# A change to a kernel

A Trainium2 kernel in raw Bass. Each change is traced through the code before it is run; then its result is given, and at the end why.

## The inputs

The reference program's inputs, by name, type and shape:

~~~text
L0_attn_x: float32 [2, 1024, 128]
L0_attn_Wq: float32 [128, 128]
L0_attn_bq: float32 [128]
L0_attn_Wk: float32 [128, 128]
L0_attn_bk: float32 [128]
L0_attn_Wv: float32 [128, 128]
L0_attn_bv: float32 [128]
L0_attn_Wo: float32 [128, 128]
L0_attn_bo: float32 [128]
L0_ffn_router_w: float32 [128, 8]
L0_ffn_router_b: float32 [8]
L0_ffn_expert_up: float32 [8, 512, 128]
L0_ffn_expert_down: float32 [8, 128, 512]
L1_attn_norm_w: float32 [128]
L1_attn_x_proj_w: float32 [136, 128]
L1_attn_dt_proj_w: float32 [128, 8]
L1_attn_dt_proj_b: float32 [128]
L1_attn_A_log: float32 [128, 64]
L1_attn_D: float32 [128]
L1_attn_out_proj_w: float32 [128, 128]
L1_ffn_w_router: float32 [128, 8]
L1_ffn_b_router: float32 [8]
L1_ffn_w1: float32 [8, 128, 256]
L1_ffn_b1: float32 [8, 256]
L1_ffn_w2: float32 [8, 256, 128]
L1_ffn_b2: float32 [8, 128]
~~~

## The kernel

This version passes the check below. Parts that the changes do not touch are left out, as marked.

~~~python
from contextlib import ExitStack
import numpy as np
import concourse.bass as bass
from concourse import mybir
ACT = mybir.ActivationFunctionType
ALU = mybir.AluOpType
AX = mybir.AxisListType
F32 = mybir.dt.float32
F32R = mybir.dt.float32r
BF16 = mybir.dt.bfloat16
I32 = mybir.dt.int32
U32 = mybir.dt.uint32
P = 128
D = 128
B, S = 2, 1024
T = B * S
NT = T // P
TB = 512
NTB = T // TB
# ... lines 20 to 26 left out
HR = 64
HP = P // HR
# ... lines 29 to 33 left out
ST_ = S // P
SCALE = HD ** -0.5
MASKED = -1e30
STATE = 64
RANK = 8
CHUNK = 64
RMS_EPS = 1e-6
NM = S // CHUNK
NSTEP = CHUNK
TU = 4
TC = 8
NC = NSTEP // TC
NUN = NSTEP // TU
W = NM * D
HALF = W // 2
RG = 4
KR = 12
RUNS = ((0, 3), (3, 2), (5, 1))
DG = 10
NDG = -(-D // DG)
DBK = 512 // (NM * TU)
BKU = D // DBK
NPART = 3
YP = 2
TI = 4
NI = NSTEP // TI
# ... lines 60 to 84 left out
def build(nc, t_in, scratch, out):
    with ExitStack() as ctx:
# ... lines 87 to 117 left out
        xpw = sb("xpw", [P, RANK + 2 * STATE])
        xpb = sb("xpb", [P, 3 * STATE])
# ... lines 120 to 124 left out
        alog = sb("alog", [P, STATE])
        apart = sb("apart", [P, NPART, STATE], BF16)
# ... lines 127 to 153 left out
        arena = sb("arena", [P, ARENA])
# ... lines 155 to 157 left out
            assert top[0] <= ARENA, top[0]
            return arena[:, top[0] - n:top[0]]
        def at(a0, n):
            assert a0 + n <= ARENA
            return arena[:, a0:a0 + n]
        wup = at(GW0, E * F0).rearrange("p (e f) -> p e f", e=E)
        wdn = at(GW0 + E * F0, E * F0).rearrange("p (e c d) -> p e c d", e=E, d=D)
        stage_f = at(SIDE0, 4096)
        table = at(SIDE0 + 4096, ST_ * D)
        cos, sin = [table[:, n * ST_ * D // 2:(n + 1) * ST_ * D // 2].rearrange("p (i f) -> p i f", i=ST_) for n in range(2)]
        maskf = at(SIDE0 + 4096 + ST_ * D, 2 * P).rearrange("p (a b) -> p a b", a=2)
        kept = SIDE0
        gxt = [at(a0, NTG * D).rearrange("p (i d) -> p i d", d=D) for a0 in (2 * S, 19072)]
        gyg = [at(a0, TOP * HT * D).rearrange("p (k i d) -> p k i d", k=TOP, d=D) for a0 in (SIDE0, 19072 + NTG * D)]
        ghT = at(SIDE0 + 2048, 2 * F0).rearrange("p (a f) -> p a f", a=2)
# ... lines 173 to 178 stand in the diff
        yt = xt
        yg = at(16128, B * HT * D).rearrange("p (b i d) -> p b i d", b=B, d=D)
        hT = at(18176, 2 * F1).rearrange("p (a c n) -> p a c n", a=2, c=F1 // P)
        hrow = at(SIDE0 + 3328, 2 * F1).rearrange("p (a f) -> p a f", a=2)
        xsT = at(SIDE0 + 3840, 2 * P).rearrange("p (a n) -> p a n", a=2)
        up1s = [at(a0, E * F1).rearrange("p (e f) -> p e f", e=E) for a0 in (24320, 4096)]
        dn1s = [at(a0 + E * F1, E * F1).rearrange("p (e c d) -> p e c d", e=E, c=F1 // P) for a0 in (24320, 4096)]
        top[0] = 0
        kzf = carve(2 * T)
        qzf = carve(2 * T)
        qkf = carve(NT * 2 * D)
        qk = qkf.rearrange("p (i c d) -> p i c d", c=2, d=D)
        probT = qkf.rearrange("p (s h q) -> p s h q", s=2, h=HG)
        vflat = carve(T + P)
        vall = vflat[:, 0:T].rearrange("p (i d) -> p i d", d=D)
# ... lines 194 to 210 left out
        czf = carve(2 * TU * NM * 32)
        cz = czf.rearrange("p (s j n) -> p s j n", s=2, j=4)
        aw = carve(D * P // 2).bitcast(BF16).rearrange("p (d n) -> p d n", n=P)
        dts0 = carve(NDG * NM * TC // 2)
# ... lines 215 to 220 left out
        usf = [stage_b[:, n * TI * 4 * D:(n + 1) * TI * 4 * D] for n in (0, 2)]
        bsf = [stage_b[:, n * TI * 4 * P:(n + 1) * TI * 4 * P] for n in (1, 3)]
        us = [f.rearrange("p (t m d) -> p t m d", m=4, d=D) for f in usf]
        bs = [f.rearrange("p (t m n) -> p t m n", m=4, n=P) for f in bsf]
        dts1 = xn[:].rearrange("p i d -> p (i d)")[:, 0:NDG * NM * TC // 2]
        dts = [f.bitcast(BF16).rearrange("p (g n) -> p g n", g=NDG) for f in (dts0, dts1)]
# ... lines 227 to 231 left out
        uparts, bparts = [decayf[1][:, n * NPART * T // 2:(n + 1) * NPART * T // 2].bitcast(BF16).rearrange(
            "p (a n) -> p a n", a=NPART) for n in range(2)]
        dtparts = arena[:, top[0] - 2 * W:top[0] - 2 * W + NPART * T // 2].bitcast(BF16).rearrange(
            "p (k a b n) -> p k a b n", k=NC, a=NPART, b=B)
# ... lines 236 to 246 left out
        apart_step = sem("apart_step")
        alog_exp = sem("alog_exp")
        aw_in = sem("aw_in")
        stored = sem("stored")
        u_out = sem("u_out")
        dt0_out = sem("dt0_out")
        b_out = sem("b_out")
        dt_out = sem("dt_out")
        u_in = [sem("u_in0"), sem("u_in1")]
        b_in = [sem("b_in0"), sem("b_in1")]
        dt_in = [sem("dt_in0"), sem("dt_in1")]
# ... lines 258 to 341 left out
        AT = {k: sem(f"att_{k}") for k in (
            "qkv_done", "qkv_copied", "qkv_taken", "rotated",
            "causal_ready", "pads_ready", "parts", "unit_split", "v_placed", "q_turned0", "q_turned1", "k_turned0", "k_turned1", "returned",
# ... lines 345 to 347 left out
        SC = {k: sem(f"scan_{k}") for k in (
            "rms_ready", "rms_std", "xr_ready", "xr_turned", "xrT_ready", "xn_turned", "xd_ready",
            "zeroed", "lo_done", "loT_ready", "dt_done", "bc_done", "b_rest", "cT_ready", "z_added", "z_ready",
# ... lines 351 to 395 left out
        after = [gelus[1]]
# ... lines 397 to 431 left out
        def _(sp):
# ... lines 433 to 440 left out
            def clear(b):
                for i0, i1 in ((0, 8), (8, 16), (16, NTG)):
                    sp.dma_start(scratch[f"xs{b}"][i0 * P:i1 * P, :].rearrange("(i p) d -> p i d", p=P),
                                 zeros[:, 0:i1 - i0, :]).then_inc(rows_clear[b], 16)
            sp.dma_start(x[:, HT:NT, :], x_dram[:, HT:NT, :]).then_inc(x_in, 16)
            sp.wait_ge(pool_step, 1)
            clear(0)
            for ex in range(0, E, 2):
                sp.dma_start(wup[:, ex:ex + 2], t_in["up0"][:, ex:ex + 2]).then_inc(weights_in, 16)
                sp.dma_start(wdn[:, ex:ex + 2], t_in["dn0"][:, ex:ex + 2]).then_inc(weights_in, 16)
            def gelu_fetch(m, b):
                sp.wait_ge(grows_moved[b], GMOVE * (2 * m + 1))
                if m == 1 and b == 0:
                    sp.wait_ge(AT["max_done"], NSB * NU)
                    sp.wait_ge(AT["st_done"], 2 * NST * (NU - 1))
                if m == 1 and b == 1:
                    sp.wait_ge(AT["proj_added"], NTB)
# ... lines 458 to 463 stand in the diff
                    sp.dma_start(scratch[f"ys{b}"][i0 * P:i1 * P, :].rearrange("(i p) d -> p i d", p=P), gxt[b][:, i0:i1, :]
# ... lines 465 to 470 stand in the diff
            sp.dma_start(rb[1][:], t_in["rb1"].partition_broadcast(P)).then_inc(later_in, 16)
            for dst, name in ((wqkv, "wqkv"), (wo, "wo"), (cos, "cos"), (sin, "sin"), (maskf, "masks")):
                sp.dma_start(dst[:], t_in[name]).then_inc(later_in, 16)
            for n, name in enumerate(("bq", "bk", "bv")):
                sp.dma_start(bqkv[:, n * D:(n + 1) * D], t_in[name].partition_broadcast(P)).then_inc(later_in, 16)
            sp.dma_start(bo[:], t_in["bo"].partition_broadcast(P)).then_inc(later_in, 16)
            for dst, name in ((xpw, "xpw"), (xpb, "xpb"), (dtw, "dtw"), (dtb, "dtb"), (dskip, "dskip"), (opw, "opw"),
                              (alog, "a_log")):
                sp.dma_start(dst[:], t_in[name]).then_inc(later_in, 16)
            sp.dma_start(nw[:], t_in["norm_w"].partition_broadcast(P)).then_inc(later_in, 16)
            gelu_put(0, 0, GSTORES[0:1])
            gelu_fetch(0, 1)
            gelu_put(0, 0, GSTORES[1:])
            gelu_put(0, 1, GSTORES)
            for v in range(NU):
                sp.wait_ge(AT["unit_split"], 2 * v + 2)
                if v >= 2:
                    sp.wait_ge(AT["s_done"], NSB * (v - 1))
                if v >= 3:
                    sp.wait_ge(AT["st_done"], 2 * NST * (v - 2))
# ... lines 491 to 496 stand in the diff
                sp.dma_start(dst, t_in[name]).then_inc(relu_weights_in, 16)
            gelu_put(1, 0, GSTORES[0:2])
            gelu_fetch(1, 1)
            gelu_put(1, 0, GSTORES[2:])
            gelu_put(1, 1, GSTORES)
            def relu_tiles(st):
                m = st["half"] // B
                def fetch(b):
                    sp.wait_ge(rows_moved[b], MOVE * (2 * m + 1))
                    for g, (i0, i1) in enumerate(LOADS):
                        sp.dma_start(xt[:, b, i0:i1, :], scratch[f"xs{b}"][i0 * P:i1 * P, :].rearrange("(i p) d -> p i d", p=P)
                                     ).then_inc(xt_in[b][g], 16)
                def put(b, stores):
                    for i0, i1 in stores:
                        sp.wait_ge(RT["y_copied"], (st["half"] + b) * NTL + i1)
                        sp.dma_start(scratch[f"ys{b}"][i0 * P:i1 * P, :].rearrange("(i p) d -> p i d", p=P), yt[:, b, i0:i1, :]
                                     ).then_inc(ys_in[b], 16)
                fetch(0)
# ... lines 515 to 520 stand in the diff
                    put(0, STORES[2:])
# ... lines 522 to 585 stand in the diff
                    sp.wait_ge(SC["in_done"], 3 * TI * (k - 1))
                    fetch_inputs(k)
                    if k % 2 == 0 and k // 2 + 1 < NC:
                        sp.wait_ge(SC["spread_done"], 2 * BKU * (k // 2))
                        fetch_dt(k // 2 + 1)
                sp.wait_ge(SC["in_done"], 3 * NSTEP)
                sp.wait_ge(SC["spread_done"], NUN * BKU)
                for dst, name in ((up1s[1], "up1"), (dn1s[1], "dn1")):
                    sp.dma_start(dst, t_in[name]).then_inc(relu_weights_in, 16)
                sp.wait_ge(SC["yT_ready"], NUN)
                relu_tiles(relus[1])
            for b in range(B):
                sp.wait_ge(RT["added"], (relus[-1]["half"] + b + 1) * HT)
                sp.dma_start(out.rearrange("(i p) d -> p i d", p=P)[:, b * HT:(b + 1) * HT, :], x[:, b * HT:(b + 1) * HT, :]
                             ).then_inc(stored, 16)
            sp.wait_ge(stored, 16 * (5 + B))
        xn_flat = xn[:].rearrange("p i d -> p (i d)")
        def xn_at(st, g):
            return g * TB if st["kind"] in ("scan", 0, 1) else 0
        def task_tensor(e, st, what, g):
            if what == "qkv":
                for i in (2 * g, 2 * g + 1):
                    qkv_tile(e, i)
            elif what == "turn":
                n = st["turn"] + g
                e.wait_ge(LN["xn_ready"], st["norm"] + g + 1)
                if not (isinstance(n, int) and n == 0):
                    e.wait_ge(LN["xnT_ready"], n)
                bank = task_bank(st, what, g)
                if bank == 0:
                    e.wait_ge(AT["proj_added"], NTB // B)
                for j in range(TPB):
                    at = xn_flat[:, bass.ds(xn_at(st, g) + j * P, P)]
                    mm = e.transpose(ps[:, bank, j * P:(j + 1) * P], at, ident[:])
# ... lines 620 to 629 left out
            elif what == "gcount":
# ... lines 631 to 634 left out
                to = ps[:, route_bank(st, g), HT * E:(2 * HT + 1) * E]
                e.matmul(to, before_b[:], chosen[:].rearrange("p i e -> p (i e)"), start=True, stop=False)
                for i in range(HT):
                    mm = e.matmul(to[:, (i + 1) * E:], ones_b[:], chosen[:, i:i + 1, :].to_broadcast([P, HT - i, E]),
# ... lines 639 to 651 left out
            elif what == "rcount":
# ... lines 653 to 655 left out
                to = ps[:, 7, HT * E:(2 * HT + 1) * E]
                e.matmul(to, before_b[:], chosen[:].rearrange("p i e -> p (i e)"), start=True, stop=False)
                for i in range(HT):
                    mm = e.matmul(to[:, (i + 1) * E:], ones_b[:], chosen[:, i:i + 1, :].to_broadcast([P, HT - i, E]),
# ... lines 660 to 676 left out
        def gelu_mixture_tensor(e, st, nxt):
# ... lines 678 to 681 left out
            m, of = st["ghalf"] // B, {}
# ... lines 683 to 685 left out
            for s in range(B * NTG + 2):
# ... lines 687 to 704 left out
                if 1 <= s <= B * NTG:
                    n1 = n - 1
                    b1, i1 = divmod(s - 1, NTG)
                    of[s - 1] = e.value_load(gexpert_of[0:1, b1, i1:i1 + 1], min_val=0, max_val=E - 1)
# ... lines 709 to 716 left out
                if s >= 2:
                    n2, ex = n - 2, of[s - 2]
# ... lines 719 to 726 left out
        def relu_mixture_tensor(e, st, nxt):
# ... lines 728 to 734 left out
            m, of = st["half"] // B, {}
# ... lines 736 to 739 left out
            for first, last in runs:
# ... lines 741 to 743 left out
                for s in range(first, last + 3):
# ... lines 745 to 759 left out
                    if first + 1 <= s <= last:
                        n1 = n - 1
                        b1, i1 = divmod(s - 1, NTL)
                        of[s - 1] = e.value_load(expert_of[0:1, b1, i1:i1 + 1], min_val=0, max_val=E - 1)
                        e.wait_ge(RT["xT_ready"], n1 + 1)
                        at_least(e, RT["h_copied"], n1 - 1)
                        e.matmul(ps[:, n1 % 2, 0:F1], xsT[:, n1 % 2, :], up1[:, bass.ds(of[s - 1], 1), :].rearrange("p e f -> p (e f)"),
# ... lines 767 to 774 left out
                    if s >= first + 3:
                        n3, ex = n - 3, of[s - 3]
                        e.wait_ge(RT["relu_done"], n3 + 1)
                        at_least(e, RT["y_copied"], n3)
                        to = ps[:, 4, 0:P]
                        e.matmul(to, ones_b[0:NPART], b2p[0:NPART, bass.ds(ex, 1), :].rearrange("p e d -> p (e d)"), start=True, stop=False)
                        for c in range(nf):
                            mm = e.matmul(to, hT[:, n3 % 2, c, :],
# ... lines 783 to 789 left out
        def unit_tensor(e, items, u, par, first):
            for what, k, n in items:
# ... lines 792 to 808 left out
                elif what == "s":
# ... lines 810 to 819 left out
                    for m, (i, half) in enumerate(group):
                        rows = slice(h % HP * HR, (h % HP + 1) * HR)
                        mm = e.matmul(ps[:, n % 2, m * w:(m + 1) * w], qT[vp][rows, i, h // HP, :],
                                      kT[v % 3][rows, 4 * half:4 * half + w // P, h // HP, :], start=True, stop=True)
                    mm.then_inc(AT["s_done"], 1)
                elif what == "st":
# ... lines 826 to 833 left out
                    for h in range(2):
                        rows = slice(h * HR, (h + 1) * HR)
                        mm = e.matmul(ps[:, 2 + 2 * pair + h, 0:w], kT[v % 3][rows, j, pair, :],
                                      qm[rows, vp, pair, half * 512 + q0:half * 512 + 512], start=True, stop=True)
# ... lines 838 to 903 left out
        def dt_piece(a, g, m2):
            of = (soft if a else zt)[:, g * TB:(g + 1) * TB].rearrange("p (l m k t) -> p m k l t", l=4, m=2, t=TC)
            return of[:, m2, 1:]
        def dt_part(a, g, m2):
            j0 = m2 * 8 + g % 2 * 4
            return dtparts[:, 1:, a, g // 2, j0 * TC:(j0 + 4) * TC].rearrange("p k (l t) -> p k l t", t=TC)
        def dt0_piece(a, b):
            of = (soft if a else zt)[:, b * S:(b + 1) * S].rearrange("p (j m k t) -> p m k j t", j=8, m=2, t=TC)
            return of[:, :, 0]
        def dt0_part(a, b):
            return dtparts[:, 0, a, b, :].rearrange("p (m j t) -> p m j t", m=2, t=TC)
        def unit_of(bank):
            return bank // BKU, bank % BKU
        def spread_bank(e, n):
# ... lines 918 to 924 stand in the diff
                d = q * DBK + j
                nk = KR * min(DG, D - d // DG * DG)
                of = dts[k % 2][0:nk, d // DG, :].rearrange("p (m t) -> p m t", t=TC)
                mm = e.matmul(ps[:, 4 + n % 2, j * 64:(j + 1) * 64], aw[0:nk, d, :],
                              of[:, :, th * TU:(th + 1) * TU], start=True, stop=True)
            mm.then_inc(SC["spread_done"], 1)
# ... lines 931 to 938 stand in the diff
                    mm = e.matmul(ps[:, r, mm_ * D:(mm_ + 1) * D], bs[k % 2][rows, t % TI, mm_, :],
                                  us[k % 2][rows, t % TI, mm_, :], start=True, stop=True)
                    if mm_ == 3 and r >= 1:
                        mm.then_inc(SC["in_done"], 1)
        def state_out(e, t):
            u, t4 = t // TU, t % TU
            if t4 == 0:
                e.wait_ge(SC["c_placed"], 2 * u + 2)
                if u >= 2:
                    e.wait_ge(SC["yT_ready"], u - 1)
            for mh in range(4):
                for ml in range(4):
                    m = 4 * mh + ml
                    mm = e.matmul(ps[32 * ml:32 * ml + 32, 6 + u % 2, 0:D], cz[:, u % 2, ml, (4 * mh + t4) * 32:(4 * mh + t4 + 1) * 32],
# ... lines 953 to 958 left out
        def scan_tensor(e):
# ... lines 960 to 973 left out
            def rows_b(g):
                if g == 0:
                    e.wait_ge(RT["y_copied"], (relus[0]["half"] + B) * NTL)
                if g >= 2:
                    e.wait_ge(SC["b_cast"], NPART * 2)
                for i in range(TPB * g, TPB * (g + 1)):
                    half = STATE * (1 - i // 8)
# ... lines 981 to 983 left out
            def rows_c(g):
# ... lines 985 to 987 left out
                e.matmul(ps[64 * b:64 * b + 64, c_bank(g), :], xpw[:, RANK + STATE:RANK + 2 * STATE],
                         ut[:, g * TB:(g + 1) * TB], start=True, stop=True).then_inc(SC["bc_done"], 1)
            def b_rest(a, g):
                e.wait_ge(SC["b_cast"], B_CASTS.index((a, g)) + 1)
                e.matmul(ps[:, 4 + g % 2, :], minus_b[:], bparts[:, NPART - 1 - a, g * TB:(g + 1) * TB],
                         start=False, stop=True, skip_group_check=True).then_inc(SC["b_rest"], 1)
            def u_rest(a, g):
                e.wait_ge(SC["u_cast"], U_CASTS.index((a, g)) + 1)
                e.matmul(ps[:, g, :], minus_b[:], uparts[:, a, g * TB:(g + 1) * TB],
# ... lines 997 to 1049 left out
            steps_of(3)
            rows_b(2)
            rows_b(3)
            rows_c(2)
            rows_c(3)
            b_rest(0, 2)
            b_rest(0, 3)
            b_rest(1, 2)
            b_rest(1, 3)
            turn_u(2)
            turn_u(3)
            u_rest(0, 2)
            u_rest(0, 3)
            skip(2)
# ... lines 1064 to 1070 stand in the diff
            inputs(e, 0, (0, 1))
            inputs(e, 0, (2, 3))
            ahead = BKU
            for t in range(NSTEP):
                todo = [n for n in range(ahead, ahead + (5 if t < 4 else 4)) if n < NUN * BKU]
                ahead += len(todo)
                for n in todo[0:1]:
                    spread_bank(e, n)
                if t + 1 < NSTEP:
                    e.wait_ge(SC["added"], 3 * t + 1)
                    inputs(e, t + 1, (0, 1))
                for n in todo[1:2]:
                    spread_bank(e, n)
                for n in todo[2:3]:
                    spread_bank(e, n)
# ... lines 1086 to 1116 left out
        def task_scalar(e, st, what, g):
            if what == "rms":
                e.wait_ge(SC["rms_ready"], g + 1)
                half = slice(g * HT, (g + 1) * HT)
# ... lines 1121 to 1236 left out
                e.copy(vall[:, i, :], ps[:, qkv_bank(i), 2 * D:3 * D]).then_inc(AT["qkv_taken"], 1)
        def attention_scalar(e):
            e.sem_inc(AT["exp_done"], 2)
            e.activation(alog[:], alog[:], ACT.Exp).then_inc(alog_exp, 1)
            def go(items, u, par, at, first=False):
                unit_scalar(e, items, u, par, first)
            go.engine = e
            units(go)
            for g in range(EARLY, NTB):
                e.wait_ge(AT["ctxT_turned"], g + 1)
                e.copy(xnT[:, g * TB:(g + 1) * TB], ps[:, g % 2, :]).then_inc(AT["ctxT_ready"], 1)
        def decay_bank(e, n):
            u, q = unit_of(n)
            d0 = q * DBK
# ... lines 1251 to 1258 stand in the diff
            e.wait_ge(SC["spread_done"], n + 1)
            to = decayf[u % 2].rearrange("p (t m d) -> p t m d", t=TU, d=D)[:, :, :, d0:d0 + DBK]
            e.activation(to, ps[:, 4 + n % 2, :].rearrange("p (d m t) -> p t m d", d=DBK, t=TU), ACT.Exp,
                         scale=-1.0).then_inc(SC["decay_ready"], 1)
        def place_c(e, u):
            if u == 0:
                e.wait_ge(SC["cT_ready"], NTB)
            if u >= 2:
                e.wait_ge(SC["y_done"], TU * (u - 1))
            for b in range(B):
                rows = slice(64 * b, 64 * b + 64)
                to = cz[rows, u % 2, :, 16 * b:16 * b + 15 * 33 + 1:33].rearrange("p l (h t) -> p l h t", t=TU)
                of = cT[rows].rearrange("p (h l t) -> p l h t", h=4, l=4)[:, :, :, u * TU:(u + 1) * TU]
                e.copy(to, of).then_inc(SC["c_placed"], 1)
# ... lines 1273 to 1277 left out
        def state_place(e, u):
            e.wait_ge(SC["y_turned"], u + 1)
            to = yT.rearrange("p (b h l m t) -> p b m h l t", b=B, h=2, l=4, m=2)
            of = ps[:, 6 + u % 2, D:2 * D].rearrange("p (l b m h t) -> p b m h l t", l=4, b=B, m=2, h=2)
            for b in range(B):
                for m2 in range(2):
                    ins = e.copy(to[:, b, m2, :, :, u * TU:(u + 1) * TU], of[:, b, m2])
            ins.then_inc(SC["yT_ready"], 1)
        def scan_scalar(e):
# ... lines 1287 to 1308 left out
            def b_cast(a, g):
                e.wait_ge(SC["bc_done"], BCS.index(("b", g)) + 1)
                at_least(e, SC["b_rest"], U_RESTS.index((a - 1, g)) + 1 if a else 0)
                e.copy(bparts[:, NPART - 1 - a, g * TB:(g + 1) * TB], ps[:, 4 + g % 2, :]).then_inc(SC["b_cast"], 1)
            def c_copy(g):
                e.wait_ge(SC["bc_done"], BCS.index(("c", g)) + 1)
                rows, h = slice(64 * (g // 2), 64 * (g // 2) + 64), g % 2
                to = cT[rows].rearrange("p (m h l t) -> p h m l t", m=2, h=2, l=4)
                e.copy(to[:, h], ps[rows, c_bank(g), :].rearrange("p (l m t) -> p m l t", l=4, m=2)).then_inc(SC["cT_ready"], 1)
# ... lines 1318 to 1325 left out
            def u_cast(a, g):
                e.wait_ge(SC["u_turned"], g + 1)
                at_least(e, SC["u_rest"], U_RESTS.index((a - 1, g)) + 1 if a else 0)
                e.copy(uparts[:, a, g * TB:(g + 1) * TB], ps[:, g, :]).then_inc(SC["u_cast"], 1)
# ... lines 1330 to 1380 left out
            e.wait_ge(SC["zeroed"], 1)
# ... lines 1382 to 1423 left out
        def split_heads(e, finish, u, par, at, which):
            full = {c: heads(rot, at + c * T) for c in which}
            if 0 in which:
                e.memset(qpad[:, par, :, :, AT_MAX:AT_MAX + 3], 0.0)
            for a in range(3):
                for c in which:
                    for n in (Q_PARTS, K_PARTS)[c][a]:
                        ins = e.tensor_copy(pads[c][:, par, :, :, n:n + HD], full[c] if a == 0 else rests[c])
                finish(ins)
                if a < 2:
                    for c in which:
                        n = (Q_PARTS, K_PARTS)[c][a][0]
                        ins = e.tensor_tensor(rests[c], full[c] if a == 0 else rests[c],
                                              pads[c][:, par, :, :, n:n + HD], ALU.subtract)
                    finish(ins)
        def rotate(e, then, b):
            half = D // 2
            t1 = qzf[:, 2 * S:2 * S + ST_ * half].rearrange("p (i f) -> p i f", f=half)
            t2 = qzf[:, 3 * S:3 * S + ST_ * half].rearrange("p (i f) -> p i f", f=half)
            tiles = slice(b * ST_, (b + 1) * ST_)
            for c in range(2):
                even, odd = qk[:, tiles, c, 0::2], qk[:, tiles, c, 1::2]
                for part, (ea, oa) in enumerate(((cos, sin), (sin, cos))):
                    e.tensor_tensor(t1, even, ea[:], ALU.mult)
                    then(e.tensor_tensor(t2, odd, oa[:], ALU.mult))
                    then(e.tensor_tensor(rotv[:, c, tiles, part * half:(part + 1) * half], t1, t2, ALU.subtract))
            e.sem_inc(AT["rotated"], 1)
        @block.gpsimd
        def _(e):
# ... lines 1453 to 1458 left out
            def split(u, par, at):
                done = [0]
                def finish(ins):
                    done[0] += 1
                    ins.then_inc(AT["parts"], 1)
                    e.wait_ge(AT["parts"], 5 * (u - 1) + done[0])
# ... lines 1465 to 1492 left out
            def attention_pool(e):
# ... lines 1494 to 1508 left out
                for a in range(NPART):
                    e.tensor_copy(apart[:, NPART - 1 - a, :], alog[:]).then_inc(apart_step, 1)
                    if a < NPART - 1:
                        e.wait_ge(apart_step, 2 * a + 1)
                        e.tensor_tensor(alog[:], alog[:], apart[:, NPART - 1 - a, :], ALU.subtract).then_inc(apart_step, 1)
                        e.wait_ge(apart_step, 2 * a + 2)
                def pool_go(items, u, par, at, first=False):
                    if not first and u < NU:
                        pool_unit(u, par, at)
                pool_go.engine = e
                units(pool_go)
            def scan_pool(e):
                for t in range(1, NSTEP):
                    u, t4 = t // TU, t % TU
                    for n in range(YP):
                        cols = slice(HALF + n * 512, HALF + (n + 1) * 512)
# ... lines 1525 to 1531 stand in the diff
                        e.tensor_tensor(hsf[t % 3][:, cols], decayf[u % 2][:, t4 * W + cols.start:t4 * W + cols.stop],
                                        hsf[(t - 1) % 3][:, cols], ALU.mult).then_inc(SC["pool_multiplied"], 1)
            def clear_pads():
                for words in padf:
                    ins = e.memset(words, 0.0)
                ins.then_inc(AT["pads_ready"], 1)
                e.wait_ge(AT["pads_ready"], 1)
                e.memset(kpad[:, :, :, :, AT_MAX:AT_MAX + 3], 1.0).then_inc(AT["pads_ready"], 1)
                e.memset(causal[:, 0:3 * P], 0.0)
                e.wait_ge(later_in, LATER)
                e.tensor_copy(causal[:, 3 * P:4 * P], maskf[:, 0, :]).then_inc(AT["causal_ready"], 1)
            def bias_parts():
                b2r, bias = b2p[0:NPART].rearrange("p e d -> p (e d)"), b2w.rearrange("p i d -> p (i d)")
                e.wait_ge(bias_in, 16)
                pool_chain(e.tensor_tensor(low_rows[0:NPART], ident[0:NPART, 1:2], ident[0:NPART, 2:3], ALU.add))
                for rows in (low_rows[0:NPART], ident[0:NPART, 2:3]):
                    pool_chain(e.tensor_copy(b2r, bias))
                    pool_chain(e.tensor_tensor(b2r, b2r, rows.to_broadcast([NPART, E * D]), ALU.mult))
# ... lines 1550 to 1552 left out
            def gelu_scatter(m, b):
# ... lines 1554 to 1556 left out
                for k in range(TOP):
                    for i in range(HT):
                        e.indirect_dma_start(scratch[f"xs{b}"], bass.IndirectOffsetOnAxis(ap=gslot_of[:, b, k, i:i + 1], axis=0),
                                             xn[:, b * HT + i, :], None).then_inc(grows_moved[b], 16)
            def gelu_gather(m, b):
                e.wait_ge(gys_in[b], 16 * len(GSTORES) * (m + 1))
                for k in range(TOP):
                    for i in range(HT):
                        e.indirect_dma_start(gyg[b][:, k, i, :], None, scratch[f"ys{b}"],
# ... lines 1566 to 1577 left out
            def relu_scatter(st, b):
                e.wait_ge(RT["slots_ready"], st["half"] + b + 1)
                for i in range(HT):
                    e.indirect_dma_start(scratch[f"xs{b}"], bass.IndirectOffsetOnAxis(ap=slot_of[:, b, i:i + 1], axis=0),
                                         xn[:, b * HT + i, :], None).then_inc(rows_moved[b], 16)
            def relu_gather(m, b):
                e.wait_ge(ys_in[b], 16 * len(STORES) * (m + 1))
                for i in range(HT):
                    e.indirect_dma_start(yg[:, b, i, :], None, scratch[f"ys{b}"],
                                         bass.IndirectOffsetOnAxis(ap=slot_of[:, b, i:i + 1], axis=0)).then_inc(rows_moved[b], 16)
            def relu_mixture_pool(e, st, nxt):
                m = st["half"] // B
                relu_scatter(st, 0)
                if st is relus[0]:
                    gelu_gather(1, 1)
# ... lines 1593 to 1600 stand in the diff
            e.memset(eps[:], LN_EPS)
            pool_chain(e.memset(zeros, 0.0))
            run_stages(e, attention_pool, scan_pool, gelu_mixture_pool, relu_mixture_pool)
        @block.vector
        def _(e):
            def link(ins):
                chained[0] += 1
                ins.then_inc(chain, 1)
                e.wait_ge(chain, chained[0])
            def task_vector(st, what, g):
                if what in ("rms", "xr"):
                    return scale_vector(what, g)
                if what in ("rpick", "rslots", "rweights", "add"):
                    return route_vector(st, what, g)
# ... lines 1615 to 1639 left out
                elif what == "norm":
# ... lines 1641 to 1648 left out
                    to = (xn_flat, xn_at(st, g))
# ... lines 1650 to 1654 left out
                    for j in range(TPB):
                        ins = e.tensor_scalar(to[0][:, bass.ds(to[1] + j * P, P)], xf[:, bass.ds(g * TB + j * P, P)],
                                              mv[:, j, 0:1], rstd[:, j:j + 1], ALU.subtract, ALU.mult)
                    ins.then_inc(LN["xn_ready"], 1)
            def scale_vector(what, g):
                if what == "rms":
                    half = slice(g * HT, (g + 1) * HT)
# ... lines 1662 to 1829 left out
            def unit_vector(items, u, par, at, first):
                for what, k, n in items:
                    v, vp = u + k, (par + k) % 2
                    if what == "s":
# ... lines 1834 to 1837 left out
                        for m, (i, half) in enumerate(group):
                            at_max = i * HG * 2 + h * 2 + half
                            to, of = maxf[:, at_max:at_max + 1], ps[:, n % 2, m * w:(m + 1) * w]
                            if i // 4 == half:
                                ins = e.tensor_tensor_reduce(masked_s[n % 2][:, m * w:(m + 1) * w], of, causal[:, 4 * P - w:4 * P], 1.0, MASKED,
                                                             ALU.add, ALU.max, to)
                            else:
                                ins = e.tensor_reduce(to, of, AX.X, ALU.max)
# ... lines 1846 to 1866 left out
                    elif what == "oturn":
# ... lines 1868 to 1873 left out
                        b, c0 = at(k) // (ST_ * D), at(k) % (ST_ * D)
                        e.tensor_tensor(
                            ctxv[:, b * ST_ + 4 * n:b * ST_ + 4 * n + 4, c0:c0 + HG * HD].rearrange("p i (h c) -> p i h c", h=HG),
# ... lines 1877 to 1891 left out
            def add_input(t, n):
                banks, cols = ((slice(0, 2), slice(0, HALF)), (2, slice(HALF, HALF + 512)), (3, slice(HALF + 512, W)))[n]
                e.wait_ge(SC["in_done"], 3 * t + n + 1)
                of = ps[:, banks, :].rearrange("p a b -> p (a b)") if n == 0 else ps[:, banks, :]
                to = hsf[t % 3][:, cols]
                if t == 0:
                    e.tensor_copy(to, of).then_inc(SC["added"], 1)
                    return
                if n == 0:
                    e.wait_ge(SC["multiplied"], t)
                else:
                    e.wait_ge(SC["pool_multiplied"], YP * (t - 1) + n)
                e.tensor_tensor(to, to, of, ALU.add).then_inc(SC["added"], 1)
            def decay_state(t):
                u, t4 = t // TU, t % TU
# ... lines 1907 to 1913 stand in the diff
                e.tensor_tensor(hsf[t % 3][:, 0:HALF], decayf[u % 2][:, t4 * W:t4 * W + HALF], hsf[(t - 1) % 3][:, 0:HALF],
                                ALU.mult).then_inc(SC["multiplied"], 1)
            def scan_vector(e):
                st = stage_of["scan"]
                parts = [slice(g * TB, (g + 1) * TB) for g in range(NTB)]
                def z_add(g):
                    e.wait_ge(SC["dt_done"], g + 1)
                    e.tensor_scalar(zt[:, parts[g]], ps[:, g, :], dtb[:, 0:1], None, ALU.add).then_inc(SC["z_added"], 1)
                def dt_first(b):
                    e.wait_ge(SC["dt_ready"], 2 * b + 2)
                    for a in range(NPART):
                        ins = e.tensor_copy(dt0_part(a, b), dt0_piece(a, b))
                        if a < NPART - 1:
                            link(ins)
                            link(e.tensor_tensor(dt0_piece(1, b), dt0_piece(a, b), dt0_part(a, b), ALU.subtract))
                    ins.then_inc(SC["dt0_cast"], 1)
                def b_cast(a, g):
                    e.wait_ge(SC["bc_done"], BCS.index(("b", g)) + 1)
                    at_least(e, SC["b_rest"], U_RESTS.index((a - 1, g)) + 1 if a else 0)
                    e.tensor_copy(bparts[:, NPART - 1 - a, parts[g]], ps[:, 4 + g % 2, :]).then_inc(SC["b_cast"], 1)
                def dt_rest(n, g):
                    e.wait_ge(SC["dt_cast"], DT_CASTS.index((n, g)) + 1)
                    for m2 in range(2):
                        ins = e.tensor_tensor(dt_piece(1, g, m2), dt_piece(n, g, m2), dt_part(n, g, m2), ALU.subtract)
                    ins.then_inc(SC["dt_rest"], 1)
                def dt_sum(g):
                    e.wait_ge(SC["ln_ready"], g + 1)
                    e.wait_ge(SC["z_added"], g + 1)
                    e.scalar_tensor_tensor(out=zt[:, parts[g]], in0=zt[:, parts[g]], scalar=0.0, in1=soft[:, parts[g]],
                                           op0=ALU.max, op1=ALU.add).then_inc(SC["dt_ready"], 1)
                def u_product(g):
                    e.wait_ge(SC["bc_done"], BCS.index(("c", 1 if g < 2 else 3)) + 1)
                    e.wait_ge(SC["dt_ready"], g + 1)
                    e.tensor_tensor(ut[:, parts[g]], zt[:, parts[g]], ut[:, parts[g]], ALU.mult).then_inc(SC["u_ready"], 1)
                def skip_add(g):
                    e.wait_ge(SC["skip_done"], g + 1)
                    e.tensor_tensor(xf[:, parts[g]], xf[:, parts[g]], ps[:, 6 + g % 2, :], ALU.add).then_inc(SC["prep_done"], 1)
# ... lines 1951 to 2021 left out
def kernel(**inputs):
# ... lines 2023 to 2026 left out
    arrays = {
# ... lines 2028 to 2034 left out
        "b1": a("L1_ffn_b1").reshape(E, F1 // P, P).transpose(2, 0, 1),
        "b2": a("L1_ffn_b2").reshape(-1),
        "xpw": a("L1_attn_x_proj_w").T,
        "xpb": np.pad(a("L1_attn_x_proj_w")[RANK:RANK + STATE].T, ((0, 0), (STATE, STATE))),
        "dtw": a("L1_attn_dt_proj_w").T,
        "dtb": a("L1_attn_dt_proj_b").reshape(D, 1), "dskip": a("L1_attn_D").reshape(D, 1),
        "opw": a("L1_attn_out_proj_w").T, "norm_w": a("L1_attn_norm_w"),
        "a_log": a("L1_attn_A_log"),
        "wqkv": np.concatenate([a("L0_attn_Wq"), a("L0_attn_Wk"), a("L0_attn_Wv")], axis=1),
        "bq": a("L0_attn_bq"), "bk": a("L0_attn_bk"), "bv": a("L0_attn_bv"),
        "wo": a("L0_attn_Wo"), "bo": a("L0_attn_bo"),
        **constants(),
    }
    arrays = {f"{k}_dram": np.ascontiguousarray(v) for k, v in arrays.items()}
    nc = bacc.Bacc("TRN2", target_bir_lowering=False, num_devices=1)
# ... lines 2050 to 2057 stand in the diff
    build(nc, t_in, scratch, out)
    r = run(nc, [arrays], core_ids=[0])
    return r.results[0]["out_dram"].reshape(B, S, D)
~~~

## The check

Each version is built for the chip and then run in the instruction-level simulator with its race detector on. The run must end, and the outputs must be finite and agree with the reference within bounds. A version can fail by a data race, a semaphore race, a deadlock, NaN or inf, wrong values, a read of memory that it has not written, or a refusal by the build. The simulator fills memory that was never written with NaN and refuses most reads of bytes that still belong to an earlier tile.

## Change 1, to the kernel above

~~~diff
--- before.py
+++ after.py
@@ -173,6 +173,7 @@
         gwup = at(5120, 2 * F0).rearrange("p (a f) -> p a f", a=2)
         gxT = at(SIDE0 + 3072, 2 * P).rearrange("p (a n) -> p a n", a=2)
         zeros = at(8192, HT * D).rearrange("p (i d) -> p i d", d=D)
+        zeros_b = at(8192, KR * STATE).bitcast(BF16)
         b2w = at(9216, E * D)[0:NPART].rearrange("p (e d) -> p e d", d=D)
         before_f = at(10240, P)
         xt = at(3 * T * 2, B * NTL * D).rearrange("p (b i d) -> p b i d", b=B, d=D)
@@ -458,6 +459,18 @@
                 for g, (i0, i1) in enumerate(GLOADS):
                     sp.dma_start(gxt[b][:, i0:i1, :], scratch[f"xs{b}"][i0 * P:i1 * P, :].rearrange("(i p) d -> p i d", p=P)
                                  ).then_inc(xt_in[b][g], 16)
+            def place_weights():
+                sp.wait_ge(apart_step, 5)
+                sp.wait_ge(stored, 16)
+                for c0, na in RUNS:
+                    for b in range(B):
+                        r0 = 2 * c0 + b
+                        sp.dma_start(scratch["ap"][r0:r0 + 2 * na - 1:2, :, b * STATE:(b + 1) * STATE].rearrange("a d n -> d a n"),
+                                     apart[:, NPART - na:NPART, :]).then_inc(stored, 16)
+            def load_weights():
+                sp.wait_ge(stored, 16 * (1 + B * len(RUNS)))
+                for dg in range(DG):
+                    sp.dma_start(aw[KR * dg:KR * (dg + 1), dg::DG, :], scratch["ap"][:, dg::DG, :]).then_inc(aw_in, 16)
             def gelu_put(m, b, stores):
                 for i0, i1 in stores:
                     sp.wait_ge(GT["y_copied"], (B * m + b) * NTG + i1)
@@ -465,6 +478,8 @@
                                  ).then_inc(gys_in[b], 16)
             gelu_fetch(0, 0)
             clear(1)
+            sp.dma_start(scratch["ap"].rearrange("r d n -> (r d) n").rearrange("(p q) n -> p (q n)", p=P), zeros_b
+                         ).then_inc(stored, 16)
             sp.dma_start(b2w.rearrange("p i d -> p (i d)"), t_in["b2"].partition_broadcast(NPART)).then_inc(bias_in, 16)
             for dst, name in ((rw[1], "rw1"), (b1c, "b1")):
                 sp.dma_start(dst[:], t_in[name]).then_inc(later_in, 16)
@@ -491,6 +506,7 @@
                 for to, pad, turned in ((qT[v % 2], qpad, f"q_turned{v % 2}"), (kT[v % 3], kpad, f"k_turned{v % 2}")):
                     sp.dma_start_transpose(to.rearrange("p i a t -> p (i a) t"),
                                            pad[:, v % 2].rearrange("p i h c -> p (i h c)")).then_inc(AT[turned], 16)
+            place_weights()
             gelu_fetch(1, 0)
             sp.wait_ge(AT["proj_added"], NTB)
             for dst, name in ((up1s[0], "up1"), (dn1s[0], "dn1")):
@@ -515,6 +531,7 @@
                 if st is relus[0]:
                     put(0, STORES)
                     fetch(1)
+                    load_weights()
                 else:
                     put(0, STORES[0:2])
                     fetch(1)
@@ -522,64 +539,51 @@
                 put(1, STORES)
             relu_tiles(relus[0])
             if "scan" in stage_of:
-                sp.wait_ge(apart_step, 5)
-                sp.dma_start(scratch["ap"].rearrange("a d n -> d a n"), apart[:]).then_inc(stored, 16)
-                sp.wait_ge(stored, 16)
-                sp.wait_ge(SC["zeroed"], 2)
-                for c0, na in RUNS:
-                    for dg in range(DG):
-                        for b in range(B):
-                            r0 = KR * dg + 2 * c0 + b
-                            sp.dma_start(aw[r0:r0 + 2 * na - 1:2, dg::DG, b * STATE:(b + 1) * STATE],
-                                         scratch["ap"][NPART - na:NPART, dg::DG, :]).then_inc(aw_in, 16)
+                def fetch_rows(to, name, k, landed):
+                    for r in range(RG):
+                        of = scratch[name][r // 2, TI * k:TI * (k + 1), :, :, r % 2, :]
+                        sp.dma_start(to[k % 2][32 * r:32 * r + KR].rearrange("p (t n) -> p t n", t=TI),
+                                     of.rearrange("t a b n -> (a b) t n")).then_inc(landed[k % 2], 16)
                 def fetch_inputs(k):
-                    for r in range(RG):
-                        m2, hh = r // 2, r % 2
+                    fetch_rows(usf, "u", k, u_in)
+                    fetch_rows(bsf, "b", k, b_in)
+                def fetch_dt(k):
+                    full = D // DG
+                    sp.dma_start(dts[k % 2][0:DG * KR, 0:full, :],
+                                 scratch["dt"][k, 0:full * DG].rearrange("(g d) r n -> (d r) g n", d=DG)).then_inc(dt_in[k % 2], 16)
+                    sp.dma_start(dts[k % 2][0:(D - full * DG) * KR, full, :],
+                                 scratch["dt"][k, full * DG:D].rearrange("d r n -> (d r) n")).then_inc(dt_in[k % 2], 16)
+                def store_rows(name, parts, t0, t1, landed):
+                    for m2 in range(2):
                         for c0, na in RUNS:
-                            rows = slice(32 * r + 2 * c0, 32 * r + 2 * c0 + 2 * na)
-                            for to, name, a0, landed in ((usf, "u", 0, u_in), (bsf, "b", NPART - na, b_in)):
-                                of = scratch[name][m2, TI * k:TI * (k + 1), a0:a0 + na, :, hh, :]
-                                sp.dma_start(to[k % 2][rows].rearrange("p (t n) -> p t n", t=TI),
-                                             of.rearrange("t a b n -> (a b) t n")).then_inc(landed[k % 2], 16)
-                def fetch_dt(k):
-                    for dg in range(DG):
-                        ng = len(range(dg, D, DG))
-                        for c0, na in RUNS:
-                            r0 = KR * dg + 2 * c0
-                            sp.dma_start(dts[k % 2][r0:r0 + 2 * na, 0:ng, :],
-                                         scratch["dt"][dg::DG, k, 0:2 * na, :].rearrange("g r n -> r g n")
-                                         ).then_inc(dt_in[k % 2], 16)
+                            a0 = 0 if name == "u" else NPART - na
+                            sp.dma_start(scratch[name][m2, t0:t1, c0:c0 + na].rearrange("t a b h n -> t a (b h n)"),
+                                         parts[m2 * CHUNK + t0:m2 * CHUNK + t1, a0:a0 + na]).then_inc(landed, 16)
+                nr = len(RUNS)
                 sp.wait_ge(SC["b_cast"], NPART * NTB)
-                for m2 in range(2):
-                    sp.dma_start(scratch["b"][m2, 0:TI].rearrange("t a b h n -> t a (b h n)"),
-                                 bparts[m2 * CHUNK:m2 * CHUNK + TI]).then_inc(stored, 16)
+                store_rows("b", bparts, 0, TI, stored)
                 sp.wait_ge(SC["dt0_cast"], B)
                 for c0, na in RUNS:
-                    sp.dma_start(scratch["dt0"][:, 2 * c0:2 * c0 + 2 * na, :],
+                    sp.dma_start(scratch["dt"][0, :, 2 * c0:2 * c0 + 2 * na, :],
                                  dtparts[:, 0, 0:na].rearrange("p a b n -> p (a b) n")).then_inc(dt0_out, 16)
-                sp.wait_ge(dt0_out, 16 * len(RUNS))
-                full = D // DG
-                sp.dma_start(dts[0][0:DG * KR, 0:full, :],
-                             scratch["dt0"][0:full * DG].rearrange("(g d) r n -> (d r) g n", d=DG)).then_inc(dt_in[0], 16)
-                sp.dma_start(dts[0][0:(D - full * DG) * KR, full, :],
-                             scratch["dt0"][full * DG:D].rearrange("d r n -> (d r) n")).then_inc(dt_in[0], 16)
+                sp.wait_ge(stored, 16 * (1 + 4 * nr))
+                fetch_rows(bsf, "b", 0, b_in)
+                sp.wait_ge(dt0_out, 16 * nr)
+                fetch_dt(0)
                 sp.wait_ge(SC["u_cast"], NPART * NTB)
-                for m2 in range(2):
-                    sp.dma_start(scratch["u"][m2, 0:TI].rearrange("t a b h n -> t a (b h n)"),
-                                 uparts[m2 * CHUNK:m2 * CHUNK + TI]).then_inc(stored, 16)
-                sp.wait_ge(stored, 16 * 5)
-                fetch_inputs(0)
+                store_rows("u", uparts, 0, TI, stored)
+                sp.wait_ge(stored, 16 * (1 + 6 * nr))
+                fetch_rows(usf, "u", 0, u_in)
                 sp.wait_ge(SC["dt_cast"], NPART * NTB)
-                sp.dma_start(scratch["dt"].rearrange("d k r n -> d (k r n)"),
-                             dtparts.rearrange("p k a b n -> p (k a b n)")).then_inc(dt_out, 16)
-                for name, parts, landed in (("u", uparts, u_out), ("b", bparts, b_out)):
-                    for m2 in range(2):
-                        sp.dma_start(scratch[name][m2, TI:CHUNK].rearrange("t a b h n -> t a (b h n)"),
-                                     parts[m2 * CHUNK + TI:(m2 + 1) * CHUNK]).then_inc(landed, 16)
-                sp.wait_ge(u_out, 16 * 2)
-                sp.wait_ge(b_out, 16 * 2)
+                for c0, na in RUNS:
+                    sp.dma_start(scratch["dt"][1:, :, 2 * c0:2 * c0 + 2 * na, :].rearrange("k d r n -> d k (r n)"),
+                                 dtparts[:, 1:, 0:na].rearrange("p k a b n -> p k (a b n)")).then_inc(dt_out, 16)
+                store_rows("u", uparts, TI, CHUNK, u_out)
+                store_rows("b", bparts, TI, CHUNK, b_out)
+                sp.wait_ge(u_out, 16 * 2 * nr)
+                sp.wait_ge(b_out, 16 * 2 * nr)
                 fetch_inputs(1)
-                sp.wait_ge(dt_out, 16)
+                sp.wait_ge(dt_out, 16 * nr)
                 sp.wait_ge(SC["xn_turned"], NTB)
                 fetch_dt(1)
                 for k in range(2, NI):
@@ -918,7 +922,7 @@
             u, q = unit_of(n)
             k, th = u * TU // TC, u % (TC // TU)
             if q == 0 and th == 0:
-                e.wait_ge(dt_in[k % 2], 16 * 2 if k == 0 else 16 * (2 - 2 * (k % 2) + DG * len(RUNS) * ((k + 1) // 2)))
+                e.wait_ge(dt_in[k % 2], 16 * 2 * (k // 2 + 1))
             if n >= 2:
                 e.wait_ge(SC["decay_ready"], n - 1)
             for j in range(DBK):
@@ -931,8 +935,8 @@
         def inputs(e, t, banks):
             k = t // TI
             if t % TI == 0 and 0 in banks:
-                e.wait_ge(u_in[k % 2], 16 * RG * len(RUNS) * (k // 2 + 1))
-                e.wait_ge(b_in[k % 2], 16 * RG * len(RUNS) * (k // 2 + 1))
+                e.wait_ge(u_in[k % 2], 16 * RG * (k // 2 + 1))
+                e.wait_ge(b_in[k % 2], 16 * RG * (k // 2 + 1))
             for mm_ in range(4):
                 for r in banks:
                     rows = slice(32 * r, 32 * r + KR)
@@ -1064,7 +1068,7 @@
             u_rest(1, 2)
             u_rest(1, 3)
             skip(3)
-            e.wait_ge(aw_in, 16 * DG * len(RUNS) * B)
+            e.wait_ge(aw_in, 16 * DG)
             for n in range(BKU):
                 spread_bank(e, n)
             e.wait_ge(SC["prep_done"], NTB)
@@ -1251,8 +1255,8 @@
             if q == 0 and u == 0:
                 e.wait_ge(SC["skip_done"], NTB)
             if q == 0 and u == 1:
-                e.wait_ge(b_out, 16 * 2)
-                e.wait_ge(u_out, 16 * 2)
+                e.wait_ge(b_out, 16 * 2 * len(RUNS))
+                e.wait_ge(u_out, 16 * 2 * len(RUNS))
             if q == 0 and u >= 2:
                 e.wait_ge(SC["multiplied"], TU * (u - 1) - 1)
                 e.wait_ge(SC["pool_multiplied"], YP * (TU * (u - 1) - 1))
@@ -1525,7 +1529,7 @@
                         if t4 == 0 and n == 0 or t == 1 and n == 0:
                             e.wait_ge(SC["decay_ready"], BKU * (u + 1))
                         if t == 1 and n == 0:
-                            e.wait_ge(dt_out, 16)
+                            e.wait_ge(dt_out, 16 * len(RUNS))
                         if t >= 3 and n == 0:
                             e.wait_ge(SC["y_done"], t - 2)
                         e.wait_ge(SC["added"], 3 * (t - 1) + 2 + n)
@@ -1593,8 +1597,7 @@
                     relu_gather(0, 0)
                 relu_scatter(st, 1)
                 if st is relus[0]:
-                    for area in (czf, aw):
-                        e.memset(area, 0.0).then_inc(SC["zeroed"], 1)
+                    e.memset(czf, 0.0).then_inc(SC["zeroed"], 1)
                 else:
                     relu_gather(m, 0)
                 relu_gather(m, 1)
@@ -1907,7 +1910,7 @@
                 if t4 == 0 or t == 1:
                     e.wait_ge(SC["decay_ready"], BKU * (u + 1))
                 if t == 1:
-                    e.wait_ge(dt_out, 16)
+                    e.wait_ge(dt_out, 16 * len(RUNS))
                 if t >= 3:
                     e.wait_ge(SC["y_done"], t - 2)
                 e.wait_ge(SC["added"], 3 * (t - 1) + 1)
@@ -2050,8 +2053,8 @@
     t_in = {k[:-5]: nc.dram_tensor(k, v.shape, mybir.dt.from_np(v.dtype), kind="ExternalInput").ap()
             for k, v in arrays.items()}
     out = nc.dram_tensor("out_dram", (T, D), F32, kind="ExternalOutput").ap()
-    shapes = {"dt": (D, NC, NPART * B, NM * TC), "u": (2, CHUNK, NPART, B, 2, 4 * D), "b": (2, CHUNK, NPART, B, 2, 4 * P), "dt0": (D, KR, NM * TC),
-              "ap": (NPART, D, STATE)}
+    shapes = {"dt": (NC, D, KR, NM * TC), "u": (2, CHUNK, KR // B, B, 2, 4 * D), "b": (2, CHUNK, KR // B, B, 2, 4 * P),
+              "ap": (KR, D, B * STATE)}
     scratch = {k: nc.dram_tensor(f"{k}_parts", v, BF16, kind="Internal").ap() for k, v in shapes.items()}
     scratch.update({f"{k}{b}": nc.dram_tensor(f"{k}{b}_rows", (NTG * P, D), F32, kind="Internal").ap()
                     for k in ("xs", "ys") for b in range(B)})
~~~

### Trace

1. Hunks in order.
   - `zeros_b`: a bf16 view of arena words 8192 to 8960.
   - SP gains `place_weights` and `load_weights` (semaphores `apart_step`, `stored`, `aw_in`; buffers `apart`, `scratch["ap"]`, `aw`).
   - SP gains a zero fill of `scratch["ap"]` after `clear(1)`.
   - The calls go after the unit loop and inside `relu_tiles(relus[0])`.
   - Scan transfers are rewritten as `fetch_rows`, `fetch_dt`, `store_rows`, with new counts on `stored`, `dt_out`, `u_out`, `b_out`.
   - Tensor waits on `dt_in`, `u_in`, `b_in`, `aw_in` change; scalar, Pool and vector waits on `b_out`, `u_out`, `dt_out` change.
   - Pool clears only `czf`, no longer `aw`.
   - Shapes of `dt`, `u`, `b`, `ap` change and `dt0` goes.

2. Zero fill shapes. `ap` is 12 x 128 x 128 = 196608 elements, or 1536 per partition. `zeros_b` is 768 words, or 1536 bf16. It lies inside `zeros`, whose 8 x 128 = 1024 words Pool clears. SP has passed `sp.wait_ge(pool_step, 1)`, as `clear(0)` also needs. The source is written and the shapes agree.

3. Do later writes reach words 8192 to 8960 while that fill still reads them? `kzf` is 0 to 4096, `qzf` 4096 to 8192 and `qkf` 8192 to 12288, so attention's `qkf` covers them. The fill increments only `stored`, and the first wait on it is `sp.wait_ge(stored, 16)` in `place_weights`, after the unit loop. No printed wait of the `qkf` writer names `stored`. Many SP transfers that are waited on follow on the same queue, such as the puts counted by `gys_in`. The Trainium skill's DMA page says a semaphore write lands after every earlier write from that SDMA engine, so a later transfer spread over all 16 engines gives physical cover, although completion is not FIFO per issuing engine in general. Whether the detector credits that is not shown. A possible race stays open.

4. `place_weights`. `apart_step` reaches 3 + 2 = 5, as waited. Runs (0,3), (3,2), (5,1) with b = 0, 1 write rows 0,2,4 / 1,3,5, then 6,8 / 7,9, then 10 / 11. All 12 rows get their own 64 columns, and the other 64 stay zero from the fill, which the wait for 16 orders first. `stored` becomes 16 x 7, the value `load_weights` awaits.

5. `load_weights` timing. It follows `fetch(1)`, which waits `rows_moved[1]` for the completed scatter of b = 1. Pool issued that scatter just before the old clearing of `aw`. So the load starts no earlier, in the order of Pool's preceding instructions, than the old clear did. The area is free by the same chain.

6. Which bytes of `aw` are written? For dg = 0 the load covers rows 0 to 11 of d = 0, 10, ..., 120. For dg = 5 it covers rows 60 to 71 of d = 5, 15, ... For dg = 9 it covers rows 108 to 119 of d = 9, ..., 119. So each d gets one block of 12 rows, at 12 * (d % 10).

7. Which bytes are read? `spread_bank` uses `aw[0:nk, d, :]` with `nk = KR * min(DG, D - d // DG * DG)`. For d = 0, nk = 120: rows 0 to 11 were loaded, while rows 12 to 119 were not. For d = 65, rows 60 to 71 were loaded out of 120. For d = 127, nk = 96 and rows 84 to 95 were loaded. The moving operand `dts[k % 2][0:nk, d // DG, :]` holds ten different d stacked 12 rows apiece, so the other rows must meet zeros for the product to select d.

8. Who supplies those zeros? Before, `for area in (czf, aw): e.memset(area, 0.0)` with `sp.wait_ge(SC["zeroed"], 2)` did. Both are gone: Pool now clears `czf` only, and the scalar wait for `zeroed` at 1 is met by that. The zeros in `ap` fill only the other-batch columns inside the 12 loaded rows. No printed line clears the off-diagonal blocks of `aw`. The suspicion stands.

9. What stands in them? The start of `aw` depends on lines left out, but it is a carved part of the shared arena, with fp32 tenants in the earlier stages. The SP wait for all of `spread_done` before loading `up1s[1]` at 4096 suggests it lies there. `gxt[0]`, `gwup`, `b2w` and `qkf` start at or near that range. Read as bf16, the low half of an ordinary fp32 word has an almost arbitrary exponent. About one in 256 is all ones, which is NaN or inf, and others are enormous. Any never-written word is NaN by the simulator's fill. Each output sums 108 such rows, so NaN or inf is expected almost at once. A huge finite negative sum also gives inf in `ACT.Exp` with `scale=-1.0`. The decay then enters `hsf` and the output.

10. Scan input counts. `fetch_rows` makes 4 transfers per name and k, matching `16 * RG * (k // 2 + 1)`. `fetch_dt` makes 2, matching `16 * 2 * (k // 2 + 1)`. With full = 12, it loads 120 rows for groups 0 to 11 and 96 rows for group 12, matching nk. These close.

11. Store counts. After 7 on `stored`, `store_rows("b")` adds 2 x 3 = 6, making 13 = 1 + 4 * 3. The u store adds 6, making 19 = 1 + 6 * 3. `dt0_out` and `dt_out` take 3 each, and `u_out` and `b_out` take 6 each, all as waited. Every `dt`, `u` and `b` row in 0 to 11 is stored before its fetch.

12. Last wait. `sp.wait_ge(stored, 16 * (5 + B))` is unchanged at 112, while `stored` is already 304 before the two output stores. It no longer holds the end for them. Nothing printed reads `out` afterwards, so the consequence inside the simulator is unclear. It is a weakness rather than the first failure.

13. Weighing. The surest fault is the uncleared off-diagonal part of `aw`, read by the very first `spread_bank` on every schedule; old fp32 bits taken as bf16 should give NaN or inf through the exponentials. The unreleased read of `zeros_b` against `qkf` comes earlier in the run but is only a possible race. Finite wrong values are a lesser alternative, should the stale bits happen to be tame. The forecast is NaN or inf.

Verdict before the run: it produces NaN or inf (chance of passing: 5 in 100).

### Result

The version produced NaN or inf.

~~~text
NonfiniteError: arena has 13 nan elements, 0.08463541666666667%
~~~

## Trying a fix

Steps 7 and 8. Thirteen NaN at 0.0846 percent imply 15360 elements, the 120 x 128 of `aw[0:nk, d, :]`. Clearing must return before `load_weights`; Pool's earlier place already fits the tenants. Step 12's final `stored` count must also rise, to 19 transfers plus `B`.

~~~diff
--- before.py
+++ after.py
@@ -470,4 +470,5 @@
             def load_weights():
                 sp.wait_ge(stored, 16 * (1 + B * len(RUNS)))
+                sp.wait_ge(SC["zeroed"], 2)
                 for dg in range(DG):
                     sp.dma_start(aw[KR * dg:KR * (dg + 1), dg::DG, :], scratch["ap"][:, dg::DG, :]).then_inc(aw_in, 16)
@@ -603,5 +604,5 @@
                 sp.dma_start(out.rearrange("(i p) d -> p i d", p=P)[:, b * HT:(b + 1) * HT, :], x[:, b * HT:(b + 1) * HT, :]
                              ).then_inc(stored, 16)
-            sp.wait_ge(stored, 16 * (5 + B))
+            sp.wait_ge(stored, 16 * (1 + 6 * len(RUNS) + B))
         xn_flat = xn[:].rearrange("p i d -> p (i d)")
         def xn_at(st, g):
@@ -1598,5 +1599,6 @@
                 relu_scatter(st, 1)
                 if st is relus[0]:
-                    e.memset(czf, 0.0).then_inc(SC["zeroed"], 1)
+                    for area in (czf, aw):
+                        e.memset(area, 0.0).then_inc(SC["zeroed"], 1)
                 else:
                     relu_gather(m, 0)
~~~

Every row of `aw` is zero before ten loads place the diagonal blocks, and `aw_in` carries that order to the matmuls. Pool clears after a scatter that `fetch(1)` already awaits, and its earlier gathers need only earlier puts, so the new wait closes no cycle. The final count is 336, which is reached. The earlier fetch into `bsf[0]` and the read of `zeros_b` remain possible races, a smaller risk than success. Chance of passing: 80 in 100.

The patched version passed the check.

The pass confirms that `aw` needed its clear, and the patch cures the fault: the zeros return and the load waits for them. It gives up dropping Pool's `aw` clear, and `put(1, STORES)` now queues behind that wait. The wait could also stand beside the `load_weights()` call. No run tested the final count of 336 alone, so that hunk is not proven; the patched version was not run on a chip.

## Why change 1 failed

The deciding rule is that every row in the contraction is summed: the Trainium skill's page "TensorE: Matmul & The Clock Gate" has the matmul compute `lhsT.T @ rhs`, so a chip would add the stale rows too (not run). Before the change, Pool's clear and SP's wait for `zeroed` at 2 stood ahead of every load into `aw`.

The trace in hindsight. Steps 6 to 8 decided it. Step 9, "Each output sums 108 such rows", is false for d from 120 to 127, where nk is 96 and the count is 84. For those d the moving operand of step 7 holds eight different d, not ten. The path through the exponentials in steps 9 and 13 was not needed, since the 15360 elements that the message implies match the operand `aw[0:nk, d, :]` itself at nk = 120. Step 9's placing of `aw`, and so its list of the earlier tenants of that range, rested on left-out lines.

Step 12's stale wait was real; the patched version has `16 * (1 + 6 * len(RUNS) + B)`. Step 3's `zeros_b` read stays in the patched version, which passed. Within one ring a later packet's write comes after an earlier packet's read, but nothing is ordered across engines, so the cover depends on how the later transfers are spread, as step 3 says.

To carry over. When a change removes a clear of a matmul operand that is loaded block by block, compare the rows each matmul reads with the rows the new load writes, and find who zeroes the rest.
